# Scatter step of the GNN main loop: per-tile strips plus fold matmul replaced by a direct transposed accumulation in PSUM, with the matching rework of the collect, norm and accumulate synchronisation

A Trainium2 kernel in raw Bass, reviewed for correctness before it was run.

## The reference

~~~python
import numpy as np
import jax
import jax.numpy as jnp
def _softmax(x, axis=-1):
    return jax.nn.softmax(x, axis=axis)
def _gelu(x):
    return jax.nn.gelu(x, approximate=True)
def _silu(x):
    return jax.nn.silu(x)
def _sigmoid(x):
    return jax.nn.sigmoid(x)
def _layernorm(x, axis=-1, eps=1e-05):
    m = jnp.mean(x, axis=axis, keepdims=True)
    v = jnp.var(x, axis=axis, keepdims=True)
    return (x - m) / jnp.sqrt(v + eps)
def _scatter_add(tgt, idx, src, axis=0):
    return tgt.at[idx].add(src)
def _segment_sum(src, seg, n):
    return jax.ops.segment_sum(src, seg, n)
kernel_name = 'mk_gnn_resnorm_d1_gnn_r8_5393a1'
def setup_inputs(seed: int=0):
    np.random.seed(seed)
    _w = jnp.asarray
    def _rec_inputs():
        import jax
        import jax.numpy as jnp
        _gk = jax.random.key(seed)
        x = -0.000202 + 1 * jax.random.normal(jax.random.fold_in(_gk, 1), (6250, 128), jnp.float32)
        _s = jax.random.randint(jax.random.fold_in(_gk, 2), (100000,), 0, 6250, jnp.int32)
        _d = jax.random.randint(jax.random.fold_in(_gk, 3), (100000,), 0, 6250, jnp.int32)
        _loop = jnp.arange(6250, dtype=jnp.int32)
        src = jnp.concatenate([_s, _d, _loop])
        dst = jnp.concatenate([_d, _s, _loop])
        _o = jnp.argsort(dst, stable=True)
        src = src[_o]
        dst = dst[_o]
        edge_attr_32 = 0.000196303 + 1.00016 * jax.random.normal(jax.random.fold_in(_gk, 12), (206250, 32), jnp.float32)
        edge_attr_32_n2 = 0.000196303 + 1.00016 * jax.random.normal(jax.random.fold_in(_gk, 13), (206250, 32), jnp.float32)
        edge_weight = jax.random.uniform(jax.random.fold_in(_gk, 14), (206250,), jnp.float32, 0.0, 0.999999)
        return (x, src, dst, edge_attr_32, edge_attr_32_n2, edge_weight)
    x, src, dst, edge_attr_32, edge_attr_32_n2, edge_weight = _rec_inputs()
    def _L0_gnn_setup():
        import jax, jax.numpy as jnp
        import numpy as np
        N_NODES = 6250
        N_EDGES = 100000
        D = 128
        D_RAD = 32
        D_SPH = 32
        NUM_HEADS = 8
        HEAD_DIM = D // NUM_HEADS
        AVG_NUM_NEIGHBORS = 16.0
        key = jax.random.key(seed)
        ks = jax.random.split(key, 17)
        s = lambda fan_in: 1.0 / np.sqrt(fan_in)
        return {'node_feats': jax.random.normal(ks[0], (N_NODES, D), jnp.float32), 'edge_feats': jax.random.normal(ks[1], (N_EDGES, D_RAD), jnp.float32), 'chi_scalar': jax.random.normal(ks[2], (N_EDGES, D_SPH), jnp.float32), 'cutoffs': jax.random.uniform(ks[3], (N_EDGES,), jnp.float32), 'senders': jax.random.randint(ks[4], (N_EDGES,), 0, N_NODES, jnp.int32), 'receivers': jax.random.randint(ks[5], (N_EDGES,), 0, N_NODES, jnp.int32), 'rad_W1': jax.random.normal(ks[6], (D_RAD, D), jnp.float32) * s(D_RAD), 'rad_b1': jnp.zeros((D,), jnp.float32), 'rad_W2': jax.random.normal(ks[7], (D, D), jnp.float32) * s(D), 'rad_b2': jnp.zeros((D,), jnp.float32), 'sph_W1': jax.random.normal(ks[8], (D_SPH, D), jnp.float32) * s(D_SPH), 'sph_b1': jnp.zeros((D,), jnp.float32), 'sph_W2': jax.random.normal(ks[9], (D, D), jnp.float32) * s(D), 'sph_b2': jnp.zeros((D,), jnp.float32), 'Wq': jax.random.normal(ks[10], (D, D), jnp.float32) * s(D), 'Wk': jax.random.normal(ks[11], (D, D), jnp.float32) * s(D), 'Wv': jax.random.normal(ks[12], (D, D), jnp.float32) * s(D)}
    _L0_gnn_all = _L0_gnn_setup()
    _L0_gnn_in = {k: v for k, v in _L0_gnn_all.items() if k in ('rad_W1', 'rad_b1', 'rad_W2', 'rad_b2', 'sph_W1', 'sph_b1', 'sph_W2', 'sph_b2', 'Wq', 'Wk', 'Wv')}
    del _L0_gnn_all
    return {'x': x, 'src': src, 'dst': dst, 'edge_attr_32': edge_attr_32, 'edge_attr_32_n2': edge_attr_32_n2, 'edge_weight': edge_weight, 'L0_gnn_rad_W1': _L0_gnn_in['rad_W1'], 'L0_gnn_rad_b1': _L0_gnn_in['rad_b1'], 'L0_gnn_rad_W2': _L0_gnn_in['rad_W2'], 'L0_gnn_rad_b2': _L0_gnn_in['rad_b2'], 'L0_gnn_sph_W1': _L0_gnn_in['sph_W1'], 'L0_gnn_sph_b1': _L0_gnn_in['sph_b1'], 'L0_gnn_sph_W2': _L0_gnn_in['sph_W2'], 'L0_gnn_sph_b2': _L0_gnn_in['sph_b2'], 'L0_gnn_Wq': _L0_gnn_in['Wq'], 'L0_gnn_Wk': _L0_gnn_in['Wk'], 'L0_gnn_Wv': _L0_gnn_in['Wv']}
def reference(x, src, dst, edge_attr_32, edge_attr_32_n2, edge_weight, L0_gnn_rad_W1, L0_gnn_rad_b1, L0_gnn_rad_W2, L0_gnn_rad_b2, L0_gnn_sph_W1, L0_gnn_sph_b1, L0_gnn_sph_W2, L0_gnn_sph_b2, L0_gnn_Wq, L0_gnn_Wk, L0_gnn_Wv):
    import jax
    import jax.numpy as jnp
    def _L0_gnn_ref(node_feats, edge_feats, chi_scalar, cutoffs, senders, receivers, rad_W1, rad_b1, rad_W2, rad_b2, sph_W1, sph_b1, sph_W2, sph_b2, Wq, Wk, Wv):
        import jax, jax.numpy as jnp
        import numpy as np
        N_NODES = 6250
        N_EDGES = 100000
        D = 128
        D_RAD = 32
        D_SPH = 32
        NUM_HEADS = 8
        HEAD_DIM = D // NUM_HEADS
        AVG_NUM_NEIGHBORS = 16.0
        n_nodes = node_feats.shape[0]
        w_ij = jax.nn.silu(edge_feats @ rad_W1 + rad_b1) @ rad_W2 + rad_b2
        w_ij = w_ij + (jax.nn.silu(chi_scalar @ sph_W1 + sph_b1) @ sph_W2 + sph_b2)
        w_ij = w_ij.reshape(-1, NUM_HEADS, HEAD_DIM)
        q_i = (node_feats @ Wq).reshape(-1, NUM_HEADS, HEAD_DIM)[receivers]
        k_j = (node_feats @ Wk).reshape(-1, NUM_HEADS, HEAD_DIM)[senders]
        alpha = (q_i * w_ij * k_j).sum(axis=-1) / jnp.sqrt(jnp.float32(HEAD_DIM))
        alpha = alpha * cutoffs[:, None]
        v_j = (node_feats @ Wv)[senders].reshape(-1, NUM_HEADS, HEAD_DIM)
        out = jax.ops.segment_sum(alpha[..., None] * v_j, receivers, num_segments=n_nodes) / AVG_NUM_NEIGHBORS
        return out.reshape(-1, NUM_HEADS * HEAD_DIM)
    x = _layernorm(x + _L0_gnn_ref(x, edge_attr_32, edge_attr_32_n2, edge_weight, src, dst, L0_gnn_rad_W1, L0_gnn_rad_b1, L0_gnn_rad_W2, L0_gnn_rad_b2, L0_gnn_sph_W1, L0_gnn_sph_b1, L0_gnn_sph_W2, L0_gnn_sph_b2, L0_gnn_Wq, L0_gnn_Wk, L0_gnn_Wv), axis=-1)
    return x
_drawn_inputs = setup_inputs
def setup_inputs(seed=0):
    import zlib
    import numpy as np
    out = dict(_drawn_inputs(seed))
    spreads = {'L0_gnn_rad_b1': (0.0, 0.646),
     'L0_gnn_rad_b2': (0.0, 0.392),
     'L0_gnn_sph_b1': (0.0, 0.578),
     'L0_gnn_sph_b2': (0.0, 0.361)}
    factors = {}
    for name, (base, spread) in spreads.items():
        noise = np.random.default_rng([zlib.crc32(name.encode()), seed]).standard_normal(out[name].shape)
        drawn = base * np.exp(spread * noise) if base else spread * noise
        out[name] = jnp.asarray(drawn.astype(out[name].dtype))
    for name, factor in factors.items():
        out[name] = (out[name] * factor).astype(out[name].dtype)
    return out
~~~

## The kernel before

This version passed the check below.

Parts that the change does not touch are left out, as marked.

~~~python
import concourse.bass as bass
from concourse import mybir
from contextlib import ExitStack
D = 128
H = 8
HD = 16
R = 32
G = 512
TG = G // 128
W = 32
NPART = 3
QW = 128 // NPART
BS, BA, LOADED = 4, 4, 32
RS, RA = 0, 0
USE_S, USE_A = 3, 4
def rows_upto(g, rate):
    return rate * g // 4
def registers(rate, block, others=0):
    most = max(rows_upto(b + block, rate) - rows_upto(b, rate) for b in range(0, 4, block))
    return max(4, -(-(others + most) // 4) * 4)
QL = 2
LS, LA = registers(RS, BS, QL), registers(RA, BA)
# ... lines 23 to 39 left out
NORM_LAG, NORM_GAP = 3, 8
GUESS, NEWTON = float(0x5F3759DF), 11
# ... lines 42 to 52 left out
def gnn_program(nc, n_edges, xT, xN, srcT, dstT, dstB, dst0, dstQ, cutT, rowS, rowA, ef, w1, b1, w2r, w2s, b2r, b2s, wq, wk, wv, cst, lim, out):
# ... lines 54 to 57 left out
    ALU = mybir.AluOpType
    ACT = mybir.ActivationFunctionType
    AX = mybir.AxisListType
    N = xT.shape[1]
    NG = dst0.shape[0]
    T = NG * TG
    NC = -(-N // 128)
    NW = -(-N // W)
    NQ = -(-(NW * W + QW + 1) // 128) * 128
    NF = N // 128
    TAIL = N - NF * 128
    CUT = TAIL // 16 * 16
    NE = -(-n_edges // G)
    SE = TG * min(16, NG // 2)
    NP = -(-NE // 2)
    NQP = -(-NE // 4)
    assert NQ < 32768 and N >= 128
    KS, ES, DS, QS, HS, MS, OS, WS = 15, 3, 2, 4, 4, 4, 3, 6
    HX = min(7, NE - 1, SE // TG, -(-NC // 4) - 2)
# ... lines 77 to 80 left out
    KT = TG - 1
    at_n = norm_plan(N, n_edges, NE)
    use_n = {g: c for c, g in enumerate(at_n)}
    NN = len(at_n)
    LC = max(0, NE - 6)
    late = [c for c, g in enumerate(at_n) if g > NE - 12]
    left = list(range(NN, NC))
    NL = len(left)
# ... lines 89 to 92 left out
    kvtab = nc.dram_tensor("kvtab", [NC * 128, 2 * D], f32, kind="Internal").ap()
    qtab = nc.dram_tensor("qtab", [NQ, NPART * D], bf16, kind="Internal").ap()
    dst16 = nc.dram_tensor("dst16", [NG, G], i16, kind="Internal").ap()
    u8 = mybir.dt.uint8
    KVROW, QROW, QBYTES = 4 * 2 * D, 2 * NPART * D, 128 * 2 * D
# ... lines 98 to 101 left out
    with ctx:
        def sb(name, shape, dt):
            return ctx.enter_context(nc.sbuf_tensor(name, shape, dt))
        def sem(name):
            return nc.alloc_semaphore(name)
        sp, pool, act, dve, pe = nc.sync, nc.gpsimd, nc.scalar, nc.vector, nc.tensor
        hidden = ctx.enter_context(nc.psum_tensor("hidden", [128, 4, 512], f32))
        HB = [hidden[:, i, :] for i in range(4)]
        bank = HB + [ctx.enter_context(nc.psum_tensor(f"bank{i}", [128, 512], f32)) for i in range(4, 8)]
        WB = bank[4:6]
        QB = bank[6]
        SB = bank[7]
        accT = sb("accT", [128, NQ], f32)
        srcS = sb("srcS", [128, T], i32)
        cutS = sb("cutS", [128, T], f32)
        rel = sb("rel", [128, T], f32)
        basep = sb("basep", [128, NG], f32)
        basei = sb("basei", [1, NG], i32)
        baseq = sb("baseq", [1, 2], i32)
        npass = sb("npass", [1, 1], i32)
        cS = sb("cS", [128, 1 + W + 3 + 256 + W], f32)
        pidx = cS[:, 0:1]
        iota = cS[:, 1:1 + W]
        pmask = cS[0:3, 1 + W:4 + W]
        centre = cS[:, 4 + W:4 + W + 128]
        fold = cS[:, 4 + W + 256:4 + W + 256 + W]
        eye = cS[:, 4 + W + 128:4 + W + 256]
        W1 = sb("W1", [128, D], f32)
        W2r = sb("W2r", [D, D], f32)
        W2s = sb("W2s", [D, D], f32)
        B1 = sb("B1", [D, 2], f32)
        b2p = sb("b2p", [3, 512], bf16)
        b2f = sb("b2f", [128, D], f32)
        coef = sb("coef", [128, 2, 2 * TG * H], f32)
        ones3 = sb("ones3", [3, 128], bf16)
# ... lines 137 to 142 left out
        step = sb("step", [128, 1], f32)
        sq = sb("sq", [128, max(1, NL), D], f32)
        kvh = sb("kvh", [128, HX * TG, 2 * D], f32)
        assert BS == 4 and (NE - 1) % 4 >= 2
# ... lines 147 to 156 left out
        warm = sb("warm", [128, 1], f32)
        first = sem("m_first")
        m_kv = [sem(f"m_kv{i}") for i in range(KS)]
        m_ef = [sem(f"m_ef{i}") for i in range(ES)]
        m_db = [sem(f"m_db{i}") for i in range(DS)]
        m_qw = [sem(f"m_qw{i}") for i in range(QS)]
        m_l1, m_si, m_w, m_q, m_ot, m_oh = [
            sem(f"m_{n}") for n in ("l1", "si", "w", "q", "ot", "oh")]
        m_t1, m_t2, m_rd, m_al, m_msg, m_sc, m_acc, m_up = [
            sem(f"m_{n}") for n in ("t1", "t2", "rd", "al", "msg", "sc", "acc", "up")]
        m_part, m_fold, m_bias = sem("m_part"), sem("m_fold"), sem("m_bias")
        m_cut = sem("m_cut")
        m_half, m_qc = sem("m_half"), sem("m_qc")
        m_sq, m_nw, m_y = sem("m_sq"), sem("m_nw"), sem("m_y")
        m_sd, m_rr = sem("m_sd"), sem("m_rr")
        f_t, f_sq, f_sd, f_rs, f_y = [sem(f"f_{n}") for n in ("t", "sq", "sd", "rs", "y")]
        m_out = [sem(f"m_out{i}") for i in range(2)]
        m_kvS = [sem(f"m_kvS{i}") for i in range(2)]
        m_kvA = [sem(f"m_kvA{i}") for i in range(2)]
        last = sem("m_last")
        sems = range(first.num, last.num + 1)
        f_out = sem("f_out")
        with ExitStack() as pre:
            def psb(name, shape, dt):
                return pre.enter_context(nc.sbuf_tensor(name, shape, dt))
            assert T <= ES * 2 * G and T <= DS * 4 * G
            dsti = eft[:, :, :, :].rearrange("p k a g -> p (k a g)")[:, 0:T].bitcast(i32)
            db16 = dbt[:, :, :, :].rearrange("p b a g -> p (b a g)")[:, 0:T]
            dbi = cutS[:, :].bitcast(i32)
            d0i = psb("d0i", [128, NG], i32)
            WA = psb("WA", [D, 3 * D], f32)
            KN, QN = 2 * KS, 5
# ... lines 189 to 217 left out
            NK = -(-NC // 2)
            NQB = -(-NC // 4)
            XC = 1024
# ... lines 221 to 226 left out
            for i, c in enumerate(cuts):
                e = cuts[i + 1] if i + 1 < len(cuts) else N
                sp.dma_start(accT[:, c:e], xT[:, c:e]).then_inc(s_xt[i], 16)
            sp.dma_start(WA[:, 2 * D:3 * D], wq).then_inc(s_wq, 16)
            act.dma_start(srcS[:, 0:SE], srcT[:, 0:SE]).then_inc(s_src, 16)
# ... lines 232 to 238 left out
            act.dma_start(dsti[:, :], dstT).then_inc(s_dst, 16)
            pool.memset(accT[:, N:NQ], 0.0).then_inc(s_set, 1)
            pool.memset(ones[:, :], 1.0).then_inc(s_set, 1)
            pool.memset(ones3[:, :], 1.0).then_inc(s_set, 1)
# ... lines 243 to 263 left out
            for c in range(NC):
# ... lines 265 to 274 left out
                if c == NC * 11 // 16:
                    pe.wait_ge(s_bad, 1)
                    pe.matmul(SB[:, 0:1], ones[:, :], mm[:, 4:5], start=True, stop=True).then_inc(s_badp, 1)
            act.wait_ge(s_eps, 1)
            act.activation(warm[:, :], eps[:, :], ACT.Silu)
            for b in range(NK):
# ... lines 281 to 284 left out
                act.activation(kvs(b, n), HB[b % 3][:, 0:n * 256].rearrange("p (a f) -> p a f", a=n),
                               ACT.Copy).then_inc(s_kvc, 1)
            dch = [0]
            def link(ins):
# ... lines 289 to 317 left out
            link(dve.tensor_scalar(mm[0:1, 8:9], mm[0:1, 7:8], 0.0, None, ALU.is_lt))
            dve.tensor_tensor(mm[0:1, 4:5], mm[0:1, 4:5], mm[0:1, 8:9], ALU.add).then_inc(s_bad, 1)
            dve.tensor_tensor(b2f[:, :], b2w[:, 0:D], b2w[:, D:2 * D], ALU.add).then_inc(s_w1, 1)
            bs, br_, bt = b2w[0:3, 2 * D:3 * D], b2w[0:3, 3 * D:4 * D], b2t[:, :]
            link(dve.tensor_tensor(bs, b2w[0:3, 0:D], b2w[0:3, D:2 * D], ALU.add))
# ... lines 323 to 339 left out
            dve.tensor_tensor(grouped(rel[:, :]), grouped(dsti[:, :]), spread(base), ALU.subtract).then_inc(s_win, 1)
            dve.tensor_scalar(pairs(basep), first_of_pair(base), pidx, None, ALU.add).then_inc(s_win, 1)
            dve.tensor_copy(basei[:, :], base[0:1, :]).then_inc(s_win, 1)
            dve.tensor_scalar(baseq[:, :], base[0:1, 0:2], float(QROW), None, ALU.mult).then_inc(s_win, 1)
            nkv, nqo = [0] * KN, [0] * QN
# ... lines 345 to 365 left out
            XB = [HB[3], QB]
            PB = [(HB[0], HB[1]), (HB[2], SB)]
# ... lines 368 to 407 left out
            for b in range(NQB + 1):
                if b - 1 in at_x:
                    h = at_x.index(b - 1)
                    act.wait_ge(s_xp, h + 1)
                    if h >= 2:
                        act.wait_ge(s_hp, 2 * (h - 1))
                    act.activation(xgT[:, h % 2, :], XB[h % 2][:, :], ACT.Copy).then_inc(s_xc, 1)
                if b < NQB:
                    act.wait_ge(s_qp, b + 1)
                    if b >= QN:
                        act.wait_ge(s_qo[b % QN], 16 * (b // QN))
                    act.activation(qpart(b, 0), qfull(b), ACT.Copy).then_inc(s_q1, 1)
                if b >= 1:
                    act.wait_ge(s_r0, b)
                    act.activation(qpart(b - 1, 1), qleft(t1, b - 1), ACT.Copy).then_inc(s_q2, 1)
                if b == NQB // 2:
                    for i in range(KN):
                        act.wait_ge(s_kvo[i], nkv[i])
                if b - 3 in at_x:
                    h = at_x.index(b - 3)
                    act.wait_ge(s_hp, 2 * h + 1)
                    act.activation(kvh[:, h * TG:h * TG + 2, :], PB[h % 2][0][:, :].rearrange("p (a f) -> p a f", a=2),
                                   ACT.Copy).then_inc(s_ha, 1)
            for b in range(NQB + 1):
                if b < NQB:
# ... lines 433 to 490 left out
            for eng in (act, dve):
                eng.wait_ge(s_zo, 16 * len(range(NC * 128, NQ, 128)))
                for i in range(QN):
                    eng.wait_ge(s_qo[i], nqo[i])
# ... lines 495 to 503 left out
            pe.wait_ge(s_ha, HX)
            pe.wait_ge(s_hd, HX)
            pe.wait_ge(s_xc, HX)
            sp.wait_ge(s_win, 4)
            pe.wait_ge(s_w1, 5)
            act.wait_ge(s_w1, 5)
            pe.wait_ge(s_par, n_par)
            dve.wait_ge(s_set, 3)
        oh = sb("oh", [128, WS, TG, W], f32)
        part = sb("part", [128, 2, D], f32)
        partn = sb("partn", [128, 2, 2 * D], f32)
        hs = sb("hs", [128, HS, 2, G], f32)
        t2 = sb("t2", [128, TG, D], f32)
        msg = sb("msg", [128, MS, TG, D], f32)
        dve_base = [dve.alloc_register(f"dve_base{i}") for i in range(4)]
        sp_block = [sp.alloc_register(f"sp_block{i}") for i in range(LS)]
        sp_base, sp_row = sp_block[0:QL], sp_block[QL:LS]
        act_row = [act.alloc_register(f"act_row{i}") for i in range(LA)]
        with nc.Fori(0, passes):
            def start_of(reg, last):
                return bass.RuntimeValue.of_register_unchecked(reg, min_val=0, max_val=last)
            def kv_row(reg):
                return kv_bytes[bass.ds(start_of(reg, (N - 1) * KVROW), KVROW)].rearrange("(o f) -> o f", o=1)
            def sp_load(g):
                for a in range(0, LS, LOADED):
                    e = min(LS, a + LOADED)
                    sp.load(sp_block[a:e], rowsS[g // 4:g // 4 + 1, a:e])
            def sp_rows(g):
                for r in range(rows_upto(g, RS), rows_upto(g + 1, RS)):
                    u, p = r // 128, r % 128
                    if u < len(at_s):
                        if p == 0 and u >= 2:
                            sp.wait_ge(m_msg, at_s[u - 2] + 1)
                        sp.dma_start(kvS[p:p + 1, u % 2, :].bitcast(u8), kv_row(sp_row[r - rows_upto(g // BS * BS, RS)])
                                     ).then_inc(m_kvS[u % 2], 16)
            def query_rows(u, reg):
                if u >= QS:
                    sp.wait_ge(m_q, 2 * (u - QS) + 2)
                at = start_of(reg, NQ * QROW - QBYTES)
                sp.dma_start(qwt[:, u % QS, :].bitcast(u8),
                             q_bytes[bass.ds(at, QBYTES)].rearrange("(n f) -> n f", n=128)
                             ).then_inc(m_qw[u % QS], 16)
            def store(c):
                sp.wait_ge(m_y, c + 1)
                sp.dma_start(out[c * 128:(c + 1) * 128, :], partn[:, c % 2, D:2 * D]).then_inc(m_out[c % 2], 16)
            def rows(b):
                return sq[:, 4 * b:4 * b + len(batches[b]), :]
            def columns(b):
                return slice(batches[b][0], batches[b][-1] + 1)
            for i in range(QN):
                sp.wait_ge(s_qo[i], nqo[i])
            sp.wait_ge(s_zo, 16 * len(range(NC * 128, NQ, 128)))
            sp.load(sp_base, baseq[0:1, 0:QL])
            query_rows(0, sp_base[0])
            features(1, m_ef[1])
            for g in range(NE):
                if g % BS == 0:
                    sp_load(g)
                if g % 2 == 0 and g + 2 < NE:
                    query_rows(g // 2 + 1, sp_base[g // 2 % 2])
                b, q = g // 4 + 1, g // 4 + 2
                if b < NQP and (g == 0 or g % 4 == 2 and b >= 2):
                    if b >= DS:
                        sp.wait_ge(m_ot, 4 * (b - DS + 1))
# ... lines 568 to 596 left out
            for i in range(2):
                sp.wait_ge(m_out[i], 16 * len(range(i, NN, 2)))
            for g in range(HX, NE):
                if g == SE // TG:
# ... lines 601 to 608 left out
            def l1(p):
# ... lines 610 to 614 left out
                for i in range(2 * min(2, NE - 2 * p)):
                    if p >= 1:
                        pe.wait_ge(m_si, 2 * (p - 1) + i % 2 + 1)
                    pe.matmul(HB[i][:, :], W1[32 * i:32 * i + 32, :], eft[32 * i:32 * i + 32, q % ES, p % 2, :],
                              start=True, stop=True).then_inc(m_l1, 1)
            def gq(g):
                if g == 0:
# ... lines 622 to 627 left out
                for t in range(TG):
                    m = pe.matmul(QB[:, t * D:(t + 1) * D], ot[:, g % OS, t * 128:(t + 1) * 128],
                                  qwt[:, g // 2 % QS, :], start=True, stop=True)
                m.then_inc(m_q, 1)
            def l2(g):
                pe.wait_ge(m_si, 2 * (g // 2) + 2)
                if g >= 2:
                    pe.wait_ge(m_bias, g - 1)
                for j, w2 in ((0, W2r), (1, W2s)):
                    for t in range(TG):
                        m = pe.matmul(WB[g % 2][:, t * D:(t + 1) * D], hs[:, g % HS, j, t * 128:(t + 1) * 128],
                                      w2[:, :], start=(g < 2 and j == 0 and t == 0), stop=(g >= 2 and j == 1),
                                      skip_group_check=True)
                if g < 2:
                    m = pe.matmul(WB[g % 2][:, :], ones3[:, :], b2p[:, :], start=False, stop=True,
                                  skip_group_check=True)
                m.then_inc(m_w, 1)
            def strips(g):
                return HB[NE - 1 - g] if g >= NE - 3 else SB
            def scat(g):
                pe.wait_ge(m_msg, g + 1)
                if g >= NE - 3:
                    pe.wait_ge(m_si, 2 * NP)
                elif g >= 1:
                    pe.wait_ge(m_acc, g)
                for t in range(TG):
                    m = pe.matmul(strips(g)[32 * t:32 * t + W, 0:D], oh[:, g % WS, t, :], msg[:, g % MS, t, :],
                                  start=True, stop=True)
                if g in use_n:
                    c = use_n[g]
                    m = pe.matmul(strips(g)[:, D:2 * D], accT[:, c * 128:(c + 1) * 128], centre,
                                  start=True, stop=True)
                m.then_inc(m_sc, 1)
            def scat_whole(g):
                pe.wait_ge(m_oh, g + 2)
                pe.wait_ge(m_half, 1)
                for t in range(TG):
                    if t == TG // 2:
                        pe.wait_ge(m_msg, g + 1)
                    m = pe.matmul(strips(g)[:, 2 * D:2 * D + W], msg[:, g % MS, t, :], oh[:, g % WS, t, :],
                                  start=(t == 0), stop=(t == TG - 1))
                m.then_inc(m_sc, 1)
            def parts(g):
                if g in use_n:
                    return partn[:, use_n[g] % 2, 0:D]
                return part[:, g % 2, :]
            def fold_tiles(g):
                pe.wait_ge(m_part, g + 1)
                pe.matmul(strips(g)[:, 2 * D:2 * D + W], parts(g), fold,
                          start=True, stop=True).then_inc(m_fold, 1)
            l1(0)
            for g in range(NE):
                if 3 <= g < NE - 2:
                    scat(g - 3)
                l2(g)
                if g == NE - 2:
                    scat(g - 3)
                    gq(g)
                if g == NE - 1:
                    gq(g)
                    scat(g - 3)
                if g >= 3:
                    fold_tiles(g - 3)
                if g < NE - 2:
                    gq(g)
                if g % 2 == 0 and g // 2 + 1 < NP:
                    l1(g // 2 + 1)
            scat(NE - 3)
            scat(NE - 2)
            fold_tiles(NE - 3)
            fold_tiles(NE - 2)
            scat_whole(NE - 1)
            pe.wait_ge(m_acc, NE)
            for b, cs in enumerate(batches):
                for j, c in enumerate(cs):
                    m = pe.matmul(bank[b][:, j * D:(j + 1) * D], accT[:, c * 128:(c + 1) * 128], centre,
                                  start=True, stop=True)
                m.then_inc(f_t, 1)
            def tiles(t):
                return t.rearrange("p (t f) -> p t f", t=TG)
# ... lines 708 to 719 left out
            def bias(g):
                act.wait_ge(m_t1, g - 1)
                act.activation(tiles(WB[g % 2][:, :]),
                               b2f[:, :].rearrange("p (a f) -> p a f", a=1).broadcast_to([128, TG, D]),
                               ACT.Copy).then_inc(m_bias, 1)
            def act_rows_upto(g):
                return rows_upto(g, RA)
            def act_rows(g):
                for at, a, e in ((0, 0, min(LA, LOADED)), (2, LOADED, LA)):
                    if g % BA == at and a < e and at_a:
                        act.load(act_row[a:e], rowsA[g // BA:g // BA + 1, a:e])
                for r in range(act_rows_upto(g), act_rows_upto(g + 1)):
                    u, p = r // 128, r % 128
                    if u < len(at_a):
                        if p == 0 and u >= 2:
                            act.wait_ge(m_msg, at_a[u - 2] + 1)
                        act.dma_start(kvA[p:p + 1, u % 2, :].bitcast(u8), kv_row(act_row[r - rows_upto(g // BA * BA, RA)])
                                      ).then_inc(m_kvA[u % 2], 16)
            def square(c):
                g = at_n[c]
                act.wait_ge(m_part, g + 1)
                if c >= 1:
                    act.wait_ge(m_sq, c)
                act.activation(sq[:, 0, :], partn[:, c % 2, D:2 * D], ACT.Square, scale=D ** -0.5,
                               accum_out=ss[:, c:c + 1]).then_inc(m_sq, 1)
            def scale(c):
                act.wait_ge(m_nw, NEWTON * (c + 1))
                scale_by(c)
            def scale_by(c):
                act.activation(partn[:, c % 2, D:2 * D], partn[:, c % 2, D:2 * D], ACT.Copy,
                               scale=rs[:, c:c + 1]).then_inc(m_y, 1)
            def late_collect(g):
                act.wait_ge(m_sc, g + 1)
                if g >= 2:
                    act.wait_ge(m_fold, g - 1)
                if g in use_n:
                    c = use_n[g]
                    if c >= 2:
                        act.wait_ge(m_out[c % 2], 16 * (c // 2))
                    act.activation(partn[:, c % 2, :], strips(g)[:, 0:2 * D], ACT.Copy).then_inc(m_part, 1)
                else:
                    act.activation(part[:, g % 2, :], strips(g)[:, 0:D], ACT.Copy).then_inc(m_part, 1)
            for g in range(NE + 12):
                if g < NE and g % 2 == 0:
                    silu(g // 2)
                if 2 <= g < NE:
                    bias(g)
                if g - 5 in use_n and use_n[g - 5] not in late:
                    square(use_n[g - 5])
                if g - 12 in use_n and use_n[g - 12] not in late:
                    scale(use_n[g - 12])
                if g < NE:
                    act_rows(g)
                if g == min(3, NE - 1):
                    act.dma_start(cutS[:, SE:T], cutT[:, SE:T]).then_inc(m_cut, 16)
                if LC <= g - 4 < NE - 1:
                    late_collect(g - 4)
                if g == NE - 1:
                    act.activation(rooted[:, :], eps[:, :], ACT.Sqrt)
                    act.wait_ge(m_q, NE)
                    act.wait_ge(m_t2, NE - 1)
                    act.activation(qlast[:, :, :], tiles(QB[:, :]), ACT.Copy).then_inc(m_qc, 1)
                if g - 5 in use_n and use_n[g - 5] in late:
                    c = use_n[g - 5]
                    square(c)
                    act.wait_ge(m_sq, c + 1)
                    act.activation(var[:, c:c + 1], ss[:, c:c + 1], ACT.Sqrt, bias=eps[:, :]).then_inc(m_sd, 1)
                if g - 12 in use_n and use_n[g - 12] in late:
                    act.wait_ge(m_rr, 1)
                    scale_by(use_n[g - 12])
            for b, cs in enumerate(batches):
                act.wait_ge(f_t, b + 1)
                for j, c in enumerate(cs):
                    m = act.activation(rows(b)[:, j, :], bank[b][:, j * D:(j + 1) * D], ACT.Square,
                                       accum_out=ss[:, c:c + 1])
                m.then_inc(f_sq, 1)
                act.wait_ge(f_sq, b + 1)
                act.activation(var[:, columns(b)], ss[:, columns(b)], ACT.Sqrt, bias=eps[:, :],
                               scale=1.0 / D).then_inc(f_sd, 1)
            for b, cs in enumerate(batches):
                if cs[-1] == NF and CUT:
# ... lines 801 to 814 left out
            def window(g):
                if g >= WS:
                    dve.wait_ge(m_sc, g - WS + 1)
                dve.tensor_tensor(oh[:, g % WS, :, :],
                                  iota.rearrange("p (a w) -> p a w", a=1).broadcast_to([128, TG, W]),
                                  rel[:, g * TG:(g + 1) * TG].rearrange("p (t a) -> p t a", a=1)
                                  .broadcast_to([128, TG, W]), ALU.is_equal).then_inc(m_oh, 1)
            def weigh_window(g):
                dve.wait_ge(m_oh, g + 1)
                dve.tensor_tensor(oh[:, g % WS, :, :], oh[:, g % WS, :, :],
                                  cutS[:, g * TG:(g + 1) * TG].rearrange("p (t a) -> p t a", a=1)
                                  .broadcast_to([128, TG, W]), ALU.mult).then_inc(m_oh, 1)
            def windows_upto(g):
                return min(NE, g + 1 + min(2, max(0, g - (NE - 8) + 1)))
            def collect(g):
                dve.wait_ge(m_sc, g + 1)
                if g >= 2:
                    dve.wait_ge(m_fold, g - 1)
                if g in use_n:
                    c = use_n[g]
                    if c >= 2:
                        dve.wait_ge(m_out[c % 2], 16 * (c // 2))
                    dve.tensor_copy(partn[:, c % 2, :], strips(g)[:, 0:2 * D]).then_inc(m_part, 1)
                else:
                    dve.tensor_copy(part[:, g % 2, :], strips(g)[:, 0:D]).then_inc(m_part, 1)
            def first_guess(c):
                v, r = var[:, c:c + 1], rs[:, c:c + 1]
                dve.wait_ge(m_sq, c + 1)
                dve.tensor_scalar(v, ss[:, c:c + 1], 1e-5, None, ALU.add).then_inc(m_nw, 1)
                dve.wait_ge(m_nw, NEWTON * c + 1)
                dve.tensor_scalar(r.bitcast(i32), v.bitcast(i32), -0.5, GUESS, ALU.mult, ALU.add).then_inc(m_nw, 1)
            def refine(c, i):
                v, r = var[:, c:c + 1], rs[:, c:c + 1]
                n = NEWTON * c + 2 + 3 * i
                dve.wait_ge(m_nw, n)
                dve.tensor_scalar(step[:, :], r, r, v, ALU.mult, ALU.mult).then_inc(m_nw, 1)
                dve.wait_ge(m_nw, n + 1)
                dve.tensor_scalar(step[:, :], step[:, :], -0.5, 1.5, ALU.mult, ALU.add).then_inc(m_nw, 1)
                dve.wait_ge(m_nw, n + 2)
                dve.tensor_scalar(r, r, step[:, :], None, ALU.mult).then_inc(m_nw, 1)
            def accumulate(g):
                if g % 4 == 0:
                    dve.load(dve_base, basei[0:1, g:g + 4])
                at = dve.snap(dve_base[g % 4], min_val=0, max_val=NQ - W)
                dve.wait_ge(m_fold, g + 1)
                if g >= 1:
                    dve.wait_ge(m_acc, g)
                dve.tensor_tensor(accT[:, bass.ds(at, W)], accT[:, bass.ds(at, W)], strips(g)[:, 2 * D:2 * D + W],
                                  ALU.add).then_inc(m_acc, 1)
            def accumulate_whole(g):
                if g % 4 == 0:
                    dve.load(dve_base, basei[0:1, g:g + 4])
                at = dve.snap(dve_base[g % 4], min_val=0, max_val=NQ - W)
                dve.wait_ge(m_acc, g)
                dve.wait_ge(m_sc, g + 1)
                dve.scalar_tensor_tensor(accT[:, bass.ds(at, W)], strips(g)[:, 2 * D:2 * D + W], 1.0 / 64,
                                         accT[:, bass.ds(at, W)], ALU.mult, ALU.add).then_inc(m_acc, 1)
            def kv_rows(g):
                if g < HX:
                    return kvh[:, g * TG:(g + 1) * TG, :]
                return kvt[:, (g - HX) % KS, :, :]
            def kv_parts(g):
                rows = kv_rows(g)
                if g in use_s:
                    return (0, KT, rows[:, 0:KT, :]), (KT, TG, kvS[:, use_s[g] % 2:use_s[g] % 2 + 1, :])
# ... lines 880 to 889 left out
            for g in range(NE - 1):
# ... lines 891 to 903 left out
                if 3 <= g < NE - 2:
                    accumulate(g - 3)
                if g + 2 < NE:
                    window_T(g + 2)
                if g - 5 in use_n:
                    first_guess(use_n[g - 5])
                for i in range(3):
                    if g - 6 - i in use_n:
                        refine(use_n[g - 6 - i], i)
                dve.wait_ge(m_t1, g + 1)
                dve.wait_ge(m_q, g + 1)
                dve.tensor_tensor(t2[:, :, :], tiles(QB[:, :]), t1[:, s, :, :], ALU.mult).then_inc(m_t2, 1)
                dve.wait_ge(m_t2, g + 1)
                dve.tensor_reduce(alpha(g),
                                  t2[:, :, :].rearrange("p t (h d) -> p (t h) d", h=H),
                                  AX.X, ALU.add).then_inc(m_rd, 1)
                for k in range(windows_upto(g - 1) if g else 0, windows_upto(g)):
                    window(k)
                if 0 <= g - 2 < LC:
                    collect(g - 2)
                if g >= NE - 2:
                    accumulate(g - 3)
                if g == SE // TG:
                    dve.wait_ge(m_cut, 16)
                dve.wait_ge(m_rd, g + 1)
                dve.tensor_tensor(cut_alpha(g).rearrange("p (t h) -> p t h", h=H),
                                  alpha(g).rearrange("p (t h) -> p t h", h=H),
                                  cutS[:, g * TG:(g + 1) * TG].rearrange("p (t a) -> p t a", a=1)
                                  .broadcast_to([128, TG, H]), ALU.mult).then_inc(m_al, 1)
                dve.wait_ge(m_al, g + 1)
                for a, b, kv in kv_parts(g):
                    m = dve.tensor_tensor(msg[:, g % MS, a:b, :].rearrange("p t (h d) -> p t h d", h=H),
                                          kv[:, :, D:2 * D].rearrange("p t (h d) -> p t h d", h=H),
                                          cut_alpha(g)[:, a * H:b * H].rearrange("p (t h a) -> p t h a", h=H, a=1)
# ... lines 938 to 951 left out
            dve.tensor_tensor(wq, wq, qlast, ALU.mult).then_inc(m_t1, 1)
            accumulate(NE - 4)
            dve.wait_ge(m_t1, g + 1)
            dve.wait_ge(m_kv[(g - HX) % KS], 16 * sum(gathered(i) for i in range(HX + (g - HX) % KS, g + 1, KS)))
# ... lines 956 to 959 left out
            weighted(g, 0, TG // 2).then_inc(m_half, 1)
            head_sums(g, TG // 2, TG).then_inc(m_rd, 1)
            dve.wait_ge(m_rd, g + 2)
            weighted(g, TG // 2, TG).then_inc(m_msg, 1)
            accumulate(NE - 3)
            accumulate(NE - 2)
            for c in late:
                dve.wait_ge(m_sd, 1)
                dve.reciprocal(rs[:, c:c + 1], var[:, c:c + 1]).then_inc(m_rr, 1)
            accumulate_whole(NE - 1)
            dve.wait_ge(m_acc, NE)
            for b, cs in enumerate(batches):
                n = len(cs)
                dve.wait_ge(f_sd, b + 1)
                dve.reciprocal(rs[:, columns(b)], var[:, columns(b)]).then_inc(f_rs, 1)
                dve.wait_ge(f_rs, b + 1)
                dve.tensor_tensor(rows(b), bank[b][:, 0:n * D].rearrange("p (a f) -> p a f", a=n),
                                  rs[:, columns(b)].rearrange("p (c a) -> p c a", a=1).broadcast_to([128, n, D]),
                                  ALU.mult).then_inc(f_y, 1)
            last_start = 4 * ((NE - 1) // 4)
            pool.wait_ge(m_ot, NE)
            pool.tensor_scalar(basep[:, :], basep[:, :], float(W), None, ALU.add).then_inc(m_up, 1)
            pool.wait_ge(m_oh, NE)
            pool.tensor_scalar(rel[:, :], rel[:, :], -float(W), None, ALU.add).then_inc(m_up, 1)
            pool.wait_ge(m_up, 1)
            pool.wait_ge(m_q, NE)
            pool.wait_ge(m_acc, last_start + 1)
            pool.tensor_scalar(basei[:, :], basei[:, :], float(W), None, ALU.add).then_inc(m_up, 1)
            pool.tensor_scalar(baseq[:, :], basep[0:1, 0:2], float(QROW), None, ALU.mult).then_inc(m_up, 1)
            pool.tensor_scalar(rowsS[:, 0:QL], rowsS[:, 0:QL], float(W * QROW), None, ALU.add).then_inc(m_up, 1)
            pool.wait_ge(m_up, 5)
            for i in range(KS):
# ... lines 992 to 996 left out
def kernel(x, src, dst, edge_attr_32, edge_attr_32_n2, edge_weight, L0_gnn_rad_W1, L0_gnn_rad_b1, L0_gnn_rad_W2,
           L0_gnn_rad_b2, L0_gnn_sph_W1, L0_gnn_sph_b1, L0_gnn_sph_W2, L0_gnn_sph_b2, L0_gnn_Wq, L0_gnn_Wk, L0_gnn_Wv):
    import numpy as np
    import concourse.bacc as bacc
    from concourse.bass_utils import run_bass_kernel_spmd
    n_nodes, n_edges = x.shape[0], src.shape[0]
    ng = groups(n_edges)
    pad = ng * G - n_edges
    def arr(a):
        return np.ascontiguousarray(a)
    def edge_cols(a, mode):
        a = np.pad(arr(a), (0, pad), mode=mode)
        return arr(a.reshape(ng * TG, 128).T)
    def feat(a):
        a = np.pad(arr(a), ((0, pad), (0, 0)))
        return a.reshape(ng, G, R).transpose(0, 2, 1)
    cst = np.zeros((128, 1 + W + 3 + 256 + W), np.float32)
    cst[:, 0] = np.arange(128) // NPART
    cst[:, 1:1 + W] = np.arange(W)
    cst[0:3, 1 + W:4 + W] = np.eye(3)
    cst[:, 4 + W:4 + W + 128] = np.eye(128) - 1.0 / D
    cst[:, 4 + W + 128:4 + W + 256] = np.eye(128)
    cst[:, 4 + W + 256:] = np.tile(np.eye(W), (128 // W, 1)) / 64.0
    w1 = np.concatenate([arr(L0_gnn_rad_W1), arr(L0_gnn_sph_W1)] * 2, 0)
    dst_pad = np.pad(arr(dst), (0, pad), mode="edge")
    src_tiles = np.pad(arr(src), (0, pad)).reshape(ng, TG, 128)
    def row_table(at, rate, block, others=0):
        flat = np.zeros(rows_upto(ng, rate), src_tiles.dtype)
        flat[:128 * len(at)] = src_tiles[at, TG - 1].reshape(-1)
        table = np.zeros((ng // block, registers(rate, block, others)), src_tiles.dtype)
        for b in range(ng // block):
            rows = flat[rows_upto(b * block, rate):rows_upto((b + 1) * block, rate)]
            table[b, others:others + len(rows)] = rows
        return table.reshape(ng // 4, -1)
    def norm_limits(n_nodes, n_edges, ng):
        limit = np.zeros((1, ng), np.float32)
        for c, g in enumerate(norm_plan(n_nodes, n_edges, -(-n_edges // G))):
            limit[0, g:] = 128 * (c + 1)
# ... lines 1035 to 1053 left out
    args = {n: nc.dram_tensor(f"in_{n}", a.shape, mybir.dt.from_np(a.dtype), kind="ExternalInput").ap()
            for n, a in data.items()}
    out = nc.dram_tensor("out_0", (n_nodes, D), mybir.dt.float32, kind="ExternalOutput").ap()
# ... lines 1057 to 1060 left out
~~~

## The change

For each 512-edge group, the scatter now multiplies messages by the one-hot window with the messages stationary. The four tiles sum in PSUM straight into the transposed [D, W] window that `accT` needs. This removes the PSUM-to-SBUF copy of the strips, the second "fold" matmul, its constant matrix, the `part` buffer and the `m_fold` semaphore. The 1/64 factor moves into the `scalar_tensor_tensor` of `accumulate`, which now also serves the last group. Only groups that carry a node-norm block still copy anything out, so `m_part` now counts norm blocks instead of groups.

~~~diff
--- before.py
+++ after.py
@@ -118,14 +118,13 @@
         basep = sb("basep", [128, NG], f32)
         basei = sb("basei", [1, NG], i32)
         baseq = sb("baseq", [1, 2], i32)
         npass = sb("npass", [1, 1], i32)
-        cS = sb("cS", [128, 1 + W + 3 + 256 + W], f32)
+        cS = sb("cS", [128, 1 + W + 3 + 256], f32)
         pidx = cS[:, 0:1]
         iota = cS[:, 1:1 + W]
         pmask = cS[0:3, 1 + W:4 + W]
         centre = cS[:, 4 + W:4 + W + 128]
-        fold = cS[:, 4 + W + 256:4 + W + 256 + W]
         eye = cS[:, 4 + W + 128:4 + W + 256]
         W1 = sb("W1", [128, D], f32)
         W2r = sb("W2r", [D, D], f32)
         W2s = sb("W2s", [D, D], f32)
@@ -163,9 +162,9 @@
         m_l1, m_si, m_w, m_q, m_ot, m_oh = [
             sem(f"m_{n}") for n in ("l1", "si", "w", "q", "ot", "oh")]
         m_t1, m_t2, m_rd, m_al, m_msg, m_sc, m_acc, m_up = [
             sem(f"m_{n}") for n in ("t1", "t2", "rd", "al", "msg", "sc", "acc", "up")]
-        m_part, m_fold, m_bias = sem("m_part"), sem("m_fold"), sem("m_bias")
+        m_part, m_bias = sem("m_part"), sem("m_bias")
         m_cut = sem("m_cut")
         m_half, m_qc = sem("m_half"), sem("m_qc")
         m_sq, m_nw, m_y = sem("m_sq"), sem("m_nw"), sem("m_y")
         m_sd, m_rr = sem("m_sd"), sem("m_rr")
@@ -509,10 +508,9 @@
             act.wait_ge(s_w1, 5)
             pe.wait_ge(s_par, n_par)
             dve.wait_ge(s_set, 3)
         oh = sb("oh", [128, WS, TG, W], f32)
-        part = sb("part", [128, 2, D], f32)
-        partn = sb("partn", [128, 2, 2 * D], f32)
+        partn = sb("partn", [128, 2, D], f32)
         hs = sb("hs", [128, HS, 2, G], f32)
         t2 = sb("t2", [128, TG, D], f32)
         msg = sb("msg", [128, MS, TG, D], f32)
         dve_base = [dve.alloc_register(f"dve_base{i}") for i in range(4)]
@@ -544,9 +542,9 @@
                              q_bytes[bass.ds(at, QBYTES)].rearrange("(n f) -> n f", n=128)
                              ).then_inc(m_qw[u % QS], 16)
             def store(c):
                 sp.wait_ge(m_y, c + 1)
-                sp.dma_start(out[c * 128:(c + 1) * 128, :], partn[:, c % 2, D:2 * D]).then_inc(m_out[c % 2], 16)
+                sp.dma_start(out[c * 128:(c + 1) * 128, :], partn[:, c % 2, :]).then_inc(m_out[c % 2], 16)
             def rows(b):
                 return sq[:, 4 * b:4 * b + len(batches[b]), :]
             def columns(b):
                 return slice(batches[b][0], batches[b][-1] + 1)
@@ -643,17 +641,19 @@
                                   skip_group_check=True)
                 m.then_inc(m_w, 1)
             def strips(g):
                 return HB[NE - 1 - g] if g >= NE - 3 else SB
+            def sums(g):
+                return strips(g)[:, 2 * D:2 * D + W]
             def scat(g):
                 pe.wait_ge(m_msg, g + 1)
                 if g >= NE - 3:
                     pe.wait_ge(m_si, 2 * NP)
                 elif g >= 1:
                     pe.wait_ge(m_acc, g)
                 for t in range(TG):
-                    m = pe.matmul(strips(g)[32 * t:32 * t + W, 0:D], oh[:, g % WS, t, :], msg[:, g % MS, t, :],
-                                  start=True, stop=True)
+                    m = pe.matmul(sums(g), msg[:, g % MS, t, :], oh[:, g % WS, t, :],
+                                  start=(t == 0), stop=(t == TG - 1))
                 if g in use_n:
                     c = use_n[g]
                     m = pe.matmul(strips(g)[:, D:2 * D], accT[:, c * 128:(c + 1) * 128], centre,
                                   start=True, stop=True)
@@ -663,19 +663,11 @@
                 pe.wait_ge(m_half, 1)
                 for t in range(TG):
                     if t == TG // 2:
                         pe.wait_ge(m_msg, g + 1)
-                    m = pe.matmul(strips(g)[:, 2 * D:2 * D + W], msg[:, g % MS, t, :], oh[:, g % WS, t, :],
+                    m = pe.matmul(sums(g), msg[:, g % MS, t, :], oh[:, g % WS, t, :],
                                   start=(t == 0), stop=(t == TG - 1))
                 m.then_inc(m_sc, 1)
-            def parts(g):
-                if g in use_n:
-                    return partn[:, use_n[g] % 2, 0:D]
-                return part[:, g % 2, :]
-            def fold_tiles(g):
-                pe.wait_ge(m_part, g + 1)
-                pe.matmul(strips(g)[:, 2 * D:2 * D + W], parts(g), fold,
-                          start=True, stop=True).then_inc(m_fold, 1)
             l1(0)
             for g in range(NE):
                 if 3 <= g < NE - 2:
                     scat(g - 3)
@@ -685,18 +677,14 @@
                     gq(g)
                 if g == NE - 1:
                     gq(g)
                     scat(g - 3)
-                if g >= 3:
-                    fold_tiles(g - 3)
                 if g < NE - 2:
                     gq(g)
                 if g % 2 == 0 and g // 2 + 1 < NP:
                     l1(g // 2 + 1)
             scat(NE - 3)
             scat(NE - 2)
-            fold_tiles(NE - 3)
-            fold_tiles(NE - 2)
             scat_whole(NE - 1)
             pe.wait_ge(m_acc, NE)
             for b, cs in enumerate(batches):
                 for j, c in enumerate(cs):
@@ -735,31 +723,25 @@
                             act.wait_ge(m_msg, at_a[u - 2] + 1)
                         act.dma_start(kvA[p:p + 1, u % 2, :].bitcast(u8), kv_row(act_row[r - rows_upto(g // BA * BA, RA)])
                                       ).then_inc(m_kvA[u % 2], 16)
             def square(c):
-                g = at_n[c]
-                act.wait_ge(m_part, g + 1)
+                act.wait_ge(m_part, c + 1)
                 if c >= 1:
                     act.wait_ge(m_sq, c)
-                act.activation(sq[:, 0, :], partn[:, c % 2, D:2 * D], ACT.Square, scale=D ** -0.5,
+                act.activation(sq[:, 0, :], partn[:, c % 2, :], ACT.Square, scale=D ** -0.5,
                                accum_out=ss[:, c:c + 1]).then_inc(m_sq, 1)
             def scale(c):
                 act.wait_ge(m_nw, NEWTON * (c + 1))
                 scale_by(c)
             def scale_by(c):
-                act.activation(partn[:, c % 2, D:2 * D], partn[:, c % 2, D:2 * D], ACT.Copy,
+                act.activation(partn[:, c % 2, :], partn[:, c % 2, :], ACT.Copy,
                                scale=rs[:, c:c + 1]).then_inc(m_y, 1)
             def late_collect(g):
+                c = use_n[g]
                 act.wait_ge(m_sc, g + 1)
-                if g >= 2:
-                    act.wait_ge(m_fold, g - 1)
-                if g in use_n:
-                    c = use_n[g]
-                    if c >= 2:
-                        act.wait_ge(m_out[c % 2], 16 * (c // 2))
-                    act.activation(partn[:, c % 2, :], strips(g)[:, 0:2 * D], ACT.Copy).then_inc(m_part, 1)
-                else:
-                    act.activation(part[:, g % 2, :], strips(g)[:, 0:D], ACT.Copy).then_inc(m_part, 1)
+                if c >= 2:
+                    act.wait_ge(m_out[c % 2], 16 * (c // 2))
+                act.activation(partn[:, c % 2, :], strips(g)[:, D:2 * D], ACT.Copy).then_inc(m_part, 1)
             for g in range(NE + 12):
                 if g < NE and g % 2 == 0:
                     silu(g // 2)
                 if 2 <= g < NE:
@@ -771,9 +753,9 @@
                 if g < NE:
                     act_rows(g)
                 if g == min(3, NE - 1):
                     act.dma_start(cutS[:, SE:T], cutT[:, SE:T]).then_inc(m_cut, 16)
-                if LC <= g - 4 < NE - 1:
+                if g - 4 in use_n and g - 4 >= LC:
                     late_collect(g - 4)
                 if g == NE - 1:
                     act.activation(rooted[:, :], eps[:, :], ACT.Sqrt)
                     act.wait_ge(m_q, NE)
@@ -826,18 +808,13 @@
                                   .broadcast_to([128, TG, W]), ALU.mult).then_inc(m_oh, 1)
             def windows_upto(g):
                 return min(NE, g + 1 + min(2, max(0, g - (NE - 8) + 1)))
             def collect(g):
+                c = use_n[g]
                 dve.wait_ge(m_sc, g + 1)
-                if g >= 2:
-                    dve.wait_ge(m_fold, g - 1)
-                if g in use_n:
-                    c = use_n[g]
-                    if c >= 2:
-                        dve.wait_ge(m_out[c % 2], 16 * (c // 2))
-                    dve.tensor_copy(partn[:, c % 2, :], strips(g)[:, 0:2 * D]).then_inc(m_part, 1)
-                else:
-                    dve.tensor_copy(part[:, g % 2, :], strips(g)[:, 0:D]).then_inc(m_part, 1)
+                if c >= 2:
+                    dve.wait_ge(m_out[c % 2], 16 * (c // 2))
+                dve.tensor_copy(partn[:, c % 2, :], strips(g)[:, D:2 * D]).then_inc(m_part, 1)
             def first_guess(c):
                 v, r = var[:, c:c + 1], rs[:, c:c + 1]
                 dve.wait_ge(m_sq, c + 1)
                 dve.tensor_scalar(v, ss[:, c:c + 1], 1e-5, None, ALU.add).then_inc(m_nw, 1)
@@ -855,19 +832,13 @@
             def accumulate(g):
                 if g % 4 == 0:
                     dve.load(dve_base, basei[0:1, g:g + 4])
                 at = dve.snap(dve_base[g % 4], min_val=0, max_val=NQ - W)
-                dve.wait_ge(m_fold, g + 1)
                 if g >= 1:
                     dve.wait_ge(m_acc, g)
-                dve.tensor_tensor(accT[:, bass.ds(at, W)], accT[:, bass.ds(at, W)], strips(g)[:, 2 * D:2 * D + W],
-                                  ALU.add).then_inc(m_acc, 1)
-            def accumulate_whole(g):
-                if g % 4 == 0:
-                    dve.load(dve_base, basei[0:1, g:g + 4])
-                at = dve.snap(dve_base[g % 4], min_val=0, max_val=NQ - W)
-                dve.wait_ge(m_acc, g)
                 dve.wait_ge(m_sc, g + 1)
+                if g in use_n and g >= LC:
+                    dve.wait_ge(m_part, use_n[g] + 1)
                 dve.scalar_tensor_tensor(accT[:, bass.ds(at, W)], strips(g)[:, 2 * D:2 * D + W], 1.0 / 64,
                                          accT[:, bass.ds(at, W)], ALU.mult, ALU.add).then_inc(m_acc, 1)
             def kv_rows(g):
                 if g < HX:
@@ -918,9 +889,9 @@
                                   t2[:, :, :].rearrange("p t (h d) -> p (t h) d", h=H),
                                   AX.X, ALU.add).then_inc(m_rd, 1)
                 for k in range(windows_upto(g - 1) if g else 0, windows_upto(g)):
                     window(k)
-                if 0 <= g - 2 < LC:
+                if g - 2 in use_n and g - 2 < LC:
                     collect(g - 2)
                 if g >= NE - 2:
                     accumulate(g - 3)
                 if g == SE // TG:
@@ -965,9 +936,9 @@
             accumulate(NE - 2)
             for c in late:
                 dve.wait_ge(m_sd, 1)
                 dve.reciprocal(rs[:, c:c + 1], var[:, c:c + 1]).then_inc(m_rr, 1)
-            accumulate_whole(NE - 1)
+            accumulate(NE - 1)
             dve.wait_ge(m_acc, NE)
             for b, cs in enumerate(batches):
                 n = len(cs)
                 dve.wait_ge(f_sd, b + 1)
@@ -1009,15 +980,14 @@
         return arr(a.reshape(ng * TG, 128).T)
     def feat(a):
         a = np.pad(arr(a), ((0, pad), (0, 0)))
         return a.reshape(ng, G, R).transpose(0, 2, 1)
-    cst = np.zeros((128, 1 + W + 3 + 256 + W), np.float32)
+    cst = np.zeros((128, 1 + W + 3 + 256), np.float32)
     cst[:, 0] = np.arange(128) // NPART
     cst[:, 1:1 + W] = np.arange(W)
     cst[0:3, 1 + W:4 + W] = np.eye(3)
     cst[:, 4 + W:4 + W + 128] = np.eye(128) - 1.0 / D
     cst[:, 4 + W + 128:4 + W + 256] = np.eye(128)
-    cst[:, 4 + W + 256:] = np.tile(np.eye(W), (128 // W, 1)) / 64.0
     w1 = np.concatenate([arr(L0_gnn_rad_W1), arr(L0_gnn_sph_W1)] * 2, 0)
     dst_pad = np.pad(arr(dst), (0, pad), mode="edge")
     src_tiles = np.pad(arr(src), (0, pad)).reshape(ng, TG, 128)
     def row_table(at, rate, block, others=0):
~~~

## The check

The check is the build for the chip, then a run in the instruction-level simulator with its race detector on. The run must end, and the outputs must be finite and agree with the reference within bounds. The ways it can end:

A. it passes
B. a data race: two accesses to the same memory (SBUF, PSUM or DRAM) that nothing orders, a PSUM bank conflict among them
C. a semaphore race: a wait that different increments can meet, or an increment or clear that is not ordered with a wait and can change what the wait sees
D. deadlock or hang: instructions wait on each other for ever, whether the build finds the cycle, the simulator stops, or the run times out
E. NaN or inf turns up in an output or on the way
F. wrong values: finite, but they differ from the reference by more than the check allows
G. a read of memory that was never written or still holds another tile's data, or an access out of bounds
H. the build refuses the kernel: no space, an operand or instruction that the hardware rules do not allow, or a check of the builder such as low-precision accumulation
I. the chip stops the program with an error

## The review, before the run

Sizes used: NE = 403, LC = 397, NC = 49. `norm_plan` is not shown. About 8.25 groups fill a 128-node block, so the last norm blocks should fall near g = 391 and 399.

**Bank SB, PE write against readers.** `scat(g)` waits `m_acc >= g`, so `accumulate(g-1)` has read `sums(g-1)`.
- A norm block in columns D:2D has a second reader. For g < LC that is `collect(g)`, on DVE in trip g+2. `accumulate(g)` follows in trip g+3, so its increment comes after the copy in DVE order.
- For g >= LC the reader is ACT. The new `dve.wait_ge(m_part, use_n[g] + 1)` puts `late_collect` before `accumulate(g)`. It therefore also precedes the next PE write, and ACT and DVE never read the bank together.
- The early case has no explicit DVE wait on its own copy and rests on in-order completion. The old code already relies on that elsewhere: one increment on the last of several matmuls or activations.

**Accumulation flags.** The four matmuls use `start=(t == 0)`, `stop=(t == TG - 1)` with nothing else opening the bank between them. The norm matmul's `start=True` then clears the bank's written bits but not its data, as the Trainium skill's PSUM page states. The sum is finished by then. The old code also read columns 0:D after such a clear.

**Shapes.** `msg` [128 edges, 128] stationary and `oh` [128 edges, 32] moving give [D, W]. This is the form `scat_whole` already used. All 32 columns that are read are written.

**msg reuse (MS = 4).** Trip g overwrites the slot of g-4. The per-group `collect` wait is gone, but `accumulate(g-3)` runs earlier in the trip and waits `m_sc >= g-2`, so `scat(g-4)` is done. Trip NE-2 runs `accumulate(NE-5)` before its message write. The tail's last group shares a slot with NE-5, which that same wait covers.

**oh reuse.** `window` keeps its own wait, `m_sc >= g - WS + 1`.

**accT.** The norm matmul in `scat(g)` reads after `m_acc >= g`. `accumulate(g)` writes after `m_sc >= g+1`, which the norm matmul carries. Successive accumulations wait on `m_acc`.

**m_part counts.** DVE increments once per norm block below LC, and ACT once per block from LC on. `square(c)` waits c+1, which matches. ACT has already waited for the preceding count in `square` before its own late increment. `scat(399)` also waits `m_acc >= 399`, so the two incrementing engines are ordered.

**partn.** The slot is rewritten only after `m_out[c % 2]` reaches 16*(c//2). The halved shape is applied in copy, square, scale and store.

**Deadlock.** PE loses a wait and DVE gains none that the fold did not already imply.
- `accumulate(g-3)` in DVE trip g needs `scat(g-3)`, at the head of PE trip g. That needs `accumulate(g-4)`, from DVE trip g-1.
- `accumulate(399)` needs ACT trip 403. ACT waits there only on scatter 399, older stores and finished Newton steps, and none of these needs `accumulate(399)`.

**Last three groups.** They use HB[2], HB[1] and HB[0] after `m_si >= 2 * NP`. `accumulate` reads the same `strips(g)`. `accumulate(NE - 1)` matches the removed `accumulate_whole`.

**Moved SBUF.** `hs`, `t2` and `msg` now start 2 KiB lower over the freed prologue buffers.
- The first `hs` write should follow PE's l1. The first `t2` write follows `m_q`. Both come after PE's waits on `s_ha`, `s_hd`, `s_xc` and `s_w1`.
- ACT and DVE have waited for the `s_qo` and `s_zo` stores.
- The prologue buffers themselves are not shown, so this rests on the ordering alone.

**Numerics.** 1/64 is exact and is now applied once, in `accumulate`. The fold constant that held it is gone on both host and device, and both `cS` widths shrink alike. `scalar_tensor_tensor` has a single PSUM tensor input.

Least trusted: the early `collect`-to-`scat` ordering, which now rests on DVE order through `m_acc`, together with the moved overlays.

A 86%, B 7%, C 2%, D 1%, E 0.5%, F 1.5%, G 1%, H 0.7%, I 0.3%.

Forecast: A.

## The result

The version passed the check. It also gave the right result on a Trainium2 chip.

## Why

With NE = 403 and LC = 397, the change shortens the chain scatter, copy, fold, accumulate to scatter, accumulate. The removed waits were also ordering other accesses, so each of those accesses needs a line that still orders it.

**Reuse of bank SB.** `scat(g)` writes `sums(g)` after `elif g >= 1: pe.wait_ge(m_acc, g)`. The g-th increment comes from `accumulate(g-1)`, the last reader of the previous sums. `accumulate(g)` starts its read after `dve.wait_ge(m_sc, g + 1)`, which the group's last matmul increments. That is the norm matmul when there is one. Had the increment been on the fourth sum matmul, DVE could have read the bank while PE still wrote columns D:2D.

**Early norm copy.** For g < LC, `collect(g)` runs in DVE trip g+2 and `accumulate(g)` in trip g+3. Of these two, `scat(g+1)` waits for the increment of the latter alone. The former chain through `m_part` and `m_fold` was explicit. The new one relies on DVE finishing in program order. The race detector accepted it. Moving `collect` behind `accumulate` would have let PE write the next sums into the bank while the copy still read it.

**Late norm copy.** For g >= LC, ACT does the copy, and no DVE order covers it. `dve.wait_ge(m_part, use_n[g] + 1)` supplies the missing edge. Without it ACT and DVE could read one bank at once. The Trainium skill's PSUM page says that two reads by different engines in one bank and quadrant collide. Not run.

**Count of `m_part`.** It now rises once per norm block, so at most 49 times a pass. The wait in `square` was renumbered to `act.wait_ge(m_part, c + 1)`, the one in `accumulate` is new and counts blocks too, and PE's wait in `fold_tiles` is gone. An old `g + 1` left in `square` would have asked for a count that is never reached. Both DVE and ACT increment it. ACT's `square` of the preceding block comes earlier in ACT order and waits for that block's count, provided norm blocks lie in ascending groups at least two apart.

**Accumulation in PSUM.** `start=(t == 0)` clears the written bits once, and tiles 1 to 3 add. The norm matmul's own `start=True` clears the bank's bits only after the fourth tile, and the data stay. Issued between two tiles, it would have made the next tile overwrite the sum. `start=True` on every tile, as in the removed strips, would have kept only the last tile.

**Reuse of `msg`.** With MS = 4, DVE trip g overwrites the slot of group g-4. The per-group `collect` wait is gone, but `accumulate(g-3)` earlier in the trip waits for `scat(g-3)`. In trip 401 `accumulate(398)` also precedes the message write, and it covers the last group, 402, which shares its slot with 398.

**No cycle.** In PE trip g, `scat(g-3)` stands before `gq(g)` up to trip 400. DVE trip g waits in `accumulate(g-3)` for that scatter, whose own waits need DVE trips g-3 and g-1. In trip 401 PE issues `scat(398)` before `gq(401)`, and it needs `accumulate(397)` from DVE trip 400. In PE trip 402 `gq(402)` comes first and `scat(399)` needs `accumulate(398)` from DVE trip 401.

**Values.** The factor 1/64 left the host constant and is now in `accumulate`, once. Multiplying by a power of two does not round ordinary values. Leaving it out of `accumulate` would have left the sums 64 times too large.

**Not settled.** `norm_plan` is not printed, so the groups of the late norm blocks are an estimate. The prologue buffers beneath `hs`, `t2` and `msg` are only partly printed. Their safety is supported by the passing run and only in part by printed lines. No run leaves a single wait out.

## On a chip

A simulator pass leaves open how the real engines' timing falls around the shared bank, above all whether `collect` on DVE is always finished before the following scatter; the correct chip result supports it for the run that was made. This rests on the code and on the Trainium skill's PSUM page, which says that colliding reads can return wrong data and, near the edge of the overlap, even without an error.

## The review in hindsight

The review forecast A and was right. The deciding step was to ask, for the norm columns, which second reader the removed `m_fold` chain had protected. It then split the case at LC: DVE order through `m_acc` below it, and the new `m_part` wait from LC on. The recount of `msg` slots through `accumulate(g-3)` closed the other side effect of dropping the per-group `collect`.

There is one small weakness. For the DVE case it argued that the old code "already relies on that elsewhere: one increment on the last of several matmuls or activations". Those are PE and ACT examples, and the engine in question is DVE. The conclusion held, but the support offered was by analogy. A nearer sign is the form of the message loop, where `m = dve.tensor_tensor(...)` is reassigned for each part; the increment itself is on a line left out.

## What to carry to other kernels

When a change removes a stage and its semaphore, list every access which that semaphore ordered by the way, such as a second reader of the bank or the reuse of an input slot, and find the line that orders each one now. When a semaphore changes what it counts, renumber every wait and check which engines increment it and in what order. When several accumulation groups share a PSUM bank, check that no matmul with the start flag falls between the first and last matmul of another group there.
